# A change to a kernel

A Trainium2 kernel in raw Bass. Each change is traced through the code before it is run; then its result is given, and at the end why.

## The inputs

From the reference program:

~~~python
kernel_name = 'mk_gnn_ffn_d2_gnn_r8_d41df2'
~~~

The reference program's inputs, by name, type and shape:

~~~text
x: float32 [6250, 256]
src: int32 [100000]
dst: int32 [100000]
edge_weight: float32 [100000]
L0_gnn_W0: float32 [256, 256]
L0_gnn_as0: float32 [4, 64]
L0_gnn_ad0: float32 [4, 64]
L0_gnn_b0: float32 [256]
L0_gnn_W1: float32 [256, 256]
L0_gnn_as1: float32 [4, 64]
L0_gnn_ad1: float32 [4, 64]
L0_gnn_b1: float32 [256]
L0_gnn_W2: float32 [256, 256]
L0_gnn_as2: float32 [4, 64]
L0_gnn_ad2: float32 [4, 64]
L0_gnn_b2: float32 [256]
L0_ffn_Wr: float32 [256, 8]
L0_ffn_W1s: float32 [256, 1024]
L0_ffn_b1s: float32 [1024]
L0_ffn_W2s: float32 [1024, 256]
L0_ffn_b2s: float32 [256]
L0_ffn_W1p: float32 [8, 256, 1024]
L0_ffn_b1p: float32 [8, 1024]
L0_ffn_W2p: float32 [8, 1024, 256]
L0_ffn_b2p: float32 [8, 256]
L1_gnn_W1: float32 [256, 256]
L1_gnn_b1: float32 [256]
L1_gnn_W2: float32 [256, 256]
L1_gnn_b2: float32 [256]
L1_ffn_sW1: float32 [256, 256]
L1_ffn_sb1: float32 [256]
L1_ffn_sW2: float32 [256, 128]
L1_ffn_sb2: float32 [128]
L1_ffn_sW3: float32 [128, 256]
L1_ffn_sb3: float32 [256]
L1_ffn_eW1: float32 [4, 256, 128]
L1_ffn_eb1: float32 [4, 128]
L1_ffn_eW2: float32 [4, 128, 64]
L1_ffn_eb2: float32 [4, 64]
L1_ffn_eW3: float32 [4, 64, 256]
L1_ffn_eb3: float32 [4, 256]
L1_ffn_gW: float32 [256, 4]
L1_ffn_gb: float32 [4]
~~~

## The kernel

This version passes the check below. Parts that the changes do not touch are left out, as marked.

~~~python
from contextlib import ExitStack
import numpy as np
import concourse.bass as bass
from concourse import mybir
F32 = mybir.dt.float32
I32 = mybir.dt.int32
U32 = mybir.dt.uint32
BF16 = mybir.dt.bfloat16
ALU = mybir.AluOpType
ACT = mybir.ActivationFunctionType
AX = mybir.AxisListType
P = 128
D = 256
NN = 6250
NE = 100000
NT = -(-NN // P)
# ... lines 17 to 19 left out
H = 4
HD = D // H
# ... lines 22 to 27 left out
GC = GMAX // P
# ... lines 29 to 31 left out
NG = -(-EC // GB)
# ... lines 33 to 45 left out
HB = H * GB
TB = NG * GB
UT = 7
NB = NT // UT
CH = UT * P // 2
assert UT * NB == NT and CH <= 512
E0, F0 = 8, 1024
E1 = 4
# ... lines 54 to 67 left out
    def sb(self, name, shape, dt=F32):
        self.kit.n += 1
        return self.enter_context(self.kit.nc.sbuf_tensor(f"{name}_{self.kit.n}", shape, dt))
    def ps(self, name, shape, dt=F32):
# ... lines 72 to 79 left out
    def sem(self, name):
        self.kit.n += 1
        if not self.sems:
            self.callback(self.zero_sems)
        s = self.kit.nc.alloc_semaphore(f"{name}_{self.kit.n}")
        self.sems.append(s)
        return s
# ... lines 87 to 100 left out
        self.eng, self.sem, self.n = eng, sem, 0
# ... lines 102 to 105 left out
def ds(start, size=1):
    return bass.ds(start, size)
# ... lines 108 to 128 left out
def step_tables(nc, kit, c, a):
    with kit.stage() as st:
        sb, ps, sem = st.sb, st.ps, st.sem
# ... lines 132 to 158 left out
        tmp = sb("tmp", [P, GC])
        un = sb("un", [P, 4])
        cols = sb("cols", [P, 5])
# ... lines 162 to 171 left out
        loaded = sem("loaded")
# ... lines 173 to 183 left out
        turned = sem("turned")
# ... lines 185 to 369 left out
    return pool.indirect_dma_start(c.spread, bass.IndirectOffsetOnAxis(ap=c.first_edge[:, t:t + 1], axis=0),
                                   c.logit[:, t, H:2 * H], None, bounds_check=EP - 1, oob_is_err=False)
def norm_stage(nc, kit, c, a, X, add, outs, want):
    project, turn = want == "project", want != "rows"
    with kit.stage() as st:
        sb, ps, sem = st.sb, st.ps, st.sem
# ... lines 376 to 384 left out
        loaded = st.pool_sem("loaded")
# ... lines 386 to 389 left out
        turned = sem("turned")
        kept = sem("kept")
        rowed = sem("rowed")
        stored = sem("stored")
        passed = [sem(f"passed{k}") for k in range(4)]
        if project:
# ... lines 396 to 400 left out
            spread = st.pool_sem("spread")
# ... lines 402 to 404 left out
        with nc.Block() as block:
# ... lines 406 to 512 left out
            def _(act):
# ... lines 514 to 516 left out
                def part(i, steps):
                    for k in steps:
# ... lines 519 to 523 left out
                        if k < UT:
# ... lines 525 to 528 left out
                            to = xt[:, k, :, :] if project else outs["sbuf"][:, :, ds((i * UT + k) * P, P)]
# ... lines 530 to 551 left out
            if turn:
                @block.tensor
                def _(pe):
# ... lines 555 to 557 left out
                    with pe.Fori(0, NB) as i:
                        for k in range(UT + project):
                            if k < UT:
# ... lines 561 to 566 left out
                                ins.then_inc(turned, 1)
# ... lines 568 to 576 left out
def block_tables(nc, kit, c, a):
    L = len(c.wps)
    with kit.stage() as st:
        sb, ps, sem = st.sb, st.ps, st.sem
# ... lines 581 to 584 left out
        turned = sb("turned", [NG, 2, HB])
        pt = ps("pt", [NG, 2, HB])
        filled, stored, cuts, loaded = sem("filled"), sem("stored"), sem("cuts"), sem("loaded")
# ... lines 588 to 604 left out
        answered = [st.pool_sem(f"answered{i}") for i in range(NB)]
        with nc.Block() as block:
            @block.sync
            def _(sp):
                for k, pen in enumerate((c.pen_fwd, c.pen_bwd)):
                    sp.dma_start(c.pens[k, 0:EP].rearrange("(p j) -> p j", p=P), pen[:, :]).then_inc(stored, 16)
                sp.wait_ge(filled, 3)
                sp.dma_start(c.pens[:, EP:TB * P], far[:, :]).then_inc(stored, 16)
                sp.dma_start(c.d_rows[:, EP:TB * P], none[:, :]).then_inc(loaded, 16)
                sp.wait_ge(stored, 48)
# ... lines 615 to 620 left out
                for h in range(H):
                    for k in range(2):
                        sp.dma_start(c.penT[h * GB:(h + 1) * GB, k, :, :],
                                     c.pens[k, :].rearrange("(m b q) -> b m q", b=GB, q=P)).then_inc(loaded, 16)
                sp.wait_ge(kept, 1)
                for k in range(2):
                    sp.dma_start(c.pass_d[:, k, :], turned[:, k, :]).then_inc(bounced, 16)
                sp.wait_ge(bounced, 32)
            @block.scalar
            def _(act):
                act.wait_ge(clear, 1)
                for l in range(L):
                    act.dma_start(c.wps[l][:, :, 0:D], a[f"L0_gnn_W{l}"].rearrange("(k p) n -> p k n", p=P)
                                  ).then_inc(w_loaded[l], 16)
                    act.dma_start(c.gbiases[l][:, :], a[f"L0_gnn_b{l}"].rearrange("(a n) -> a n", a=1)
                                  .to_broadcast([P, D])).then_inc(w_loaded[l], 16)
# ... lines 637 to 650 left out
            def _(dve):
# ... lines 652 to 684 left out
                dve.wait_ge(loaded, 16 * (2 * H + 1))
                v.tensor_reduce(least[:, :, :], c.penT[:, :, :, :], AX.X, ALU.min).then_inc(reduced, 1)
# ... lines 687 to 691 left out
                v.tensor_copy(turned[:, :, :], pt[:, :, :]).then_inc(kept, 1)
# ... lines 693 to 724 left out
def attention_pass(nc, kit, c, table, accs):
    OWN = -(-EC * H // AW)
    with kit.stage() as st:
        sb, ps, sem = st.sb, st.ps, st.sem
# ... lines 729 to 733 left out
        x, up, top = sb("x", [HB, P]), sb("up", [HB, P]), sb("top", [HB, P])
# ... lines 735 to 752 left out
        turned, ended, rowed, rkept, carried = sem("turned"), sem("ended"), sem("rowed"), sem("rkept"), sem("carried")
# ... lines 754 to 768 left out
        passed = [sem(f"passed{k}") for k in range(4)]
# ... lines 770 to 775 left out
        wide = lambda ap: ap.rearrange("p o (h e) -> p o h e", e=1).to_broadcast([P, 1, H, HD])
        with nc.Block() as block:
            @block.sync
            def _(sp):
                sp.dma_start(own, c.spread.rearrange("(p j) c -> p j c", p=P)).then_inc(re_read, 16)
# ... lines 781 to 813 left out
            def _(dve):
# ... lines 815 to 855 left out
                def differ(tile):
# ... lines 857 to 861 left out
                    v.tensor_tensor(gone[:, :, :], gone[:, :, :], peak[:, :].rearrange("p (o h) -> p o h", o=1)
                                    .to_broadcast([P, 2, H]), ALU.subtract).then_inc(differed, 1)
# ... lines 864 to 876 left out
                def weigh(h, l):
                    r = rows[:, h * GB + l * W:h * GB + l * W + W, 0:D].rearrange("p s (h f) -> p s h f", h=H)
                    w = pw[:, 0, :, l * W:l * W + W].rearrange("p h (s o) -> p s h o", o=1)
                    v.tensor_tensor(r, r, w.to_broadcast([P, W, H, HD]), ALU.mult).then_inc(weighed, 1)
                def hots(q):
                    for j in range(2):
                        dve.wait_ge(stepped, q * 2 + (j + 1))
                        v.tensor_tensor(hot[j][:, :, :],
                                        c.iota[:, 0:P].rearrange("p (o n) -> p o n", o=1).to_broadcast([P, 2, P]),
                                        c.drel[:, ds(q * W + j * 2, 2)].rearrange("p (k o) -> p k o", o=1)
                                        .to_broadcast([P, 2, P]), ALU.is_equal).then_inc(hot_made, 1)
                flat = lambda ap: ap.rearrange("p o d -> p (o d)")
# ... lines 889 to 892 left out
                with dve.Fori(0, NG // 2) as i:
                    for h in range(2):
# ... lines 895 to 908 left out
                        dve.wait_ge(turned, m + 1)
# ... lines 910 to 932 left out
                        v.tensor_copy(old[:, :], flat(accs[:, ds(low), :])).then_inc(saved, 1)
# ... lines 934 to 976 left out
            def _(pe):
# ... lines 978 to 982 left out
                nc.tensor.transpose(pflag, flag[:, :], c.ident[:, :]).then_inc(rows_in, 1)
                pe.wait_ge(rows_out, 1)
                nc.tensor.transpose(pnode, lines[:, 1, 0:P], c.ident[0:H, 0:H]).then_inc(brought, 1)
                ahead = pe.alloc_register()
                pe.reg_load(ahead, c.units[0:1, 1, 0:1])
                with pe.Fori(0, NG // 2) as i:
                    for h in range(2):
# ... lines 990 to 993 left out
                        nc.tensor.transpose(pS[:, :], terms[:, :, :].rearrange("p h b -> p (h b)"), c.ident[:, :]
                                            ).then_inc(turned, 1)
# ... lines 996 to 998 left out
                        nc.tensor.transpose(prow[:, 1, :], top[:, 0:1], c.ident[0:HB, 0:HB]).then_inc(rowed, 1)
# ... lines 1000 to 1002 left out
                        nc.tensor.transpose(pcar[:, 1:2], back[:, 1:HB + 1], c.ident[0:1, 0:1]).then_inc(carried, 1)
# ... lines 1004 to 1032 left out
def edge_pass(nc, kit, c, table, accs):
    with kit.stage() as st:
        sb, ps, sem = st.sb, st.ps, st.sem
# ... lines 1036 to 1043 left out
        saved, added = sem("saved"), sem("added")
# ... lines 1045 to 1052 left out
        passed = [sem(f"passed{k}") for k in range(4)]
# ... lines 1054 to 1057 left out
        with nc.Block() as block:
# ... lines 1059 to 1080 left out
            def _(dve):
# ... lines 1082 to 1089 left out
                def weigh(h, l):
                    r = rows[:, h * GB + l * W:h * GB + l * W + W, :]
                    w = wps[:, h, l * W:l * W + W].rearrange("p (s o) -> p s o", o=1)
                    v.tensor_tensor(r, r, w.to_broadcast([P, W, D]), ALU.mult).then_inc(weighed, 1)
                def hots(q):
                    for j in range(2):
                        dve.wait_ge(stepped, q * 2 + (j + 1))
                        v.tensor_tensor(hot[j][:, :, :],
                                        c.iota[:, 0:P].rearrange("p (o n) -> p o n", o=1).to_broadcast([P, 2, P]),
                                        c.drel[:, ds(q * W + j * 2, 2)].rearrange("p (k o) -> p k o", o=1)
                                        .to_broadcast([P, 2, P]), ALU.is_equal).then_inc(hot_made, 1)
# ... lines 1101 to 1104 left out
                with dve.Fori(0, NG // 2) as i:
                    for h in range(2):
# ... lines 1107 to 1111 left out
                        v.tensor_tensor(accs[:, ds(before), 0:D], accs[:, ds(before), 0:D], old[:, :, :], ALU.add
                                        ).then_inc(added, 1)
                        v.tensor_copy(wps[:, h, :], c.ew[:, ds(m * GB, GB)]).then_inc(copied, 1)
                        dve.wait_ge(added, m + 1)
# ... lines 1116 to 1175 left out
def attention_end(nc, kit, c, table, accs, outs):
    project = "sbuf" not in outs
    with kit.stage() as st:
        sb, ps, sem = st.sb, st.ps, st.sem
        own_row = sb("own_row", [P, NT, D])
        t4, gone = sb("t4", [P, NT, H]), sb("gone", [P, 2, NT, H])
        part = sb("part", [P, 2, NT, H])
# ... lines 1183 to 1188 left out
        loaded = [sem(f"loaded{i}") for i in range(NB)]
        stored = [sem(f"stored{k}") for k in range(UT)]
        own, fin_made, turned = sem("own"), sem("fin_made"), sem("turned")
        differed, exped = sem("differed"), sem("exped")
        kept, prod, hkept = sem("kept"), sem("prod"), sem("hkept")
        spread = st.pool_sem("spread")
        passed = [sem(f"passed{k}") for k in range(4)]
        def ring2(k):
            return UT + max(k - 1, 0)
        with nc.Block() as block:
            if project:
                @block.gpsimd
                def _(pool):
                    for t in range(NT):
                        pool.wait_ge(hkept, t + 1 + UT)
                        first_terms(pool, c, t).then_inc(spread, 16)
                    pool.wait_ge(spread, 16 * NT)
            @block.vector
            def _(dve):
# ... lines 1208 to 1228 left out
                for i in range(NB):
# ... lines 1230 to 1232 left out
                    wide = lambda ap: ap.rearrange("p t (h e) -> p t h e", e=1).to_broadcast([P, UT, H, HD])
                    sums = accs[:, tiles, 0:D]
                    dve.wait_ge(loaded[i], 16)
# ... lines 1236 to 1238 left out
                    v.tensor_tensor(by_head(sums), by_head(sums), wide(part[:, 1, tiles, :]), ALU.mult).then_inc(own, 1)
# ... lines 1240 to 1242 left out
                    for k in range(UT):
                        t = slice(i * UT + k, i * UT + k + 1)
                        bias = c.gbias[:, :].rearrange("p (o d) -> p o d", o=1)
                        if project:
                            dve.wait_ge(turned, i * UT + (k + 1))
                            v.tensor_tensor(fin[:, k:k + 1, :], accs[:, t, 0:D], bias, ALU.add).then_inc(fin_made, 1)
                        else:
                            v.tensor_tensor(outs["sbuf"][:, t, :], accs[:, t, 0:D], bias, ALU.add).then_inc(fin_made, 1)
            if not project:
                @block.sync
                def _(sp):
                    for i in range(NB):
                        sp.dma_start(own_row[:, i * UT:(i + 1) * UT, :], table[i * (UT * P):(i + 1) * (UT * P), 0:D]
                                     .rearrange("(k p) d -> p k d", p=P)).then_inc(loaded[i], 16)
                    for i in range(NB):
                        sp.wait_ge(loaded[i], 16)
                @block.scalar
                def _(act):
                    act.wait_ge(differed, 1)
                    nc.scalar.activation(part[:, :, :, :], gone[:, :, :, :], ACT.Exp).then_inc(exped, 1)
            if project:
                @block.tensor
                def _(pe):
                    pe.sem_inc(turned, UT)
                    pe.sem_inc(prod, UT)
                    with pe.Fori(0, NB) as i:
                        for k in range(UT + 1):
                            if k < UT:
# ... lines 1271 to 1276 left out
                                ins.then_inc(turned, 1)
# ... lines 1278 to 1287 left out
                def _(act):
                    act.wait_ge(differed, 1)
                    nc.scalar.activation(part[:, :, :, :], gone[:, :, :, :], ACT.Exp).then_inc(exped, 1)
                    act.sem_inc(kept, UT)
                    act.sem_inc(hkept, UT)
                    with act.Fori(0, NB) as i:
                        for k in range(UT + 1):
                            if k < UT:
                                act.wait_ge(turned, i * UT + (k + 1 + UT))
                                act.wait_ge(prod, i * UT + (k + 1))
                                act.sem_inc(passed[2], 1)
                                nc.scalar.activation(xt[:, k, :, :], pT[k % 2][:, :, :], ACT.Copy).then_inc(kept, 1)
                            if k:
                                m = k - 1
                                act.wait_ge(prod, i * UT + (m + 1 + UT))
                                act.wait_ge(stored[m], i * 16 + 16)
                                act.sem_inc(passed[2], 1)
                                nc.scalar.activation(hs[:, m, :], pH[m % 2][:, :], ACT.Copy)
                                nc.scalar.activation(c.logit[:, ds(i * UT + m), :].rearrange("p o d -> p (o d)"),
                                                     pH[m % 2][:, D:D + 2 * H], ACT.Copy).then_inc(hkept, 1)
                @block.sync
                def _(sp):
                    for i in range(NB):
                        sp.dma_start(own_row[:, i * UT:(i + 1) * UT, :], table[i * (UT * P):(i + 1) * (UT * P), 0:D]
                                     .rearrange("(k p) d -> p k d", p=P)).then_inc(loaded[i], 16)
                    for k in range(UT):
                        sp.sem_inc(stored[k], 16)
                    with sp.Fori(0, NB) as i:
                        for k in range(UT):
                            sp.wait_ge(hkept, i * UT + (k + 1 + UT))
                            r = ds((i * UT + k) * P, P)
                            sp.dma_start(outs["rows"][r, :], hs[:, k, 0:RW]).then_inc(stored[k], 16)
                    for k in range(UT):
                        sp.wait_ge(stored[k], 16 * NB + 16)
def mix_end(nc, kit, c, acc, table, outs):
    with kit.stage() as st:
        sb, ps, sem = st.sb, st.ps, st.sem
# ... lines 1325 to 1330 left out
        fin_made, turned, kept = sem("fin_made"), sem("turned"), sem("kept")
        prod, hkept, made, squared = sem("prod"), sem("hkept"), sem("made"), sem("squared")
        emb_in = sem("emb_in")
        with nc.Block() as block:
# ... lines 1335 to 1342 left out
            def _(dve):
# ... lines 1344 to 1346 left out
                for t in range(NT + 2):
                    if t < NT:
# ... lines 1349 to 1351 left out
                        dve.wait_ge(turned, t + 1)
# ... lines 1353 to 1365 left out
            def _(pe):
                pe.sem_inc(turned, UT)
                for t in range(NT + 1):
                    k = t % UT
                    if t < NT:
# ... lines 1371 to 1377 left out
                        ins.then_inc(turned, 1)
# ... lines 1379 to 1388 left out
            def _(act):
                act.sem_inc(kept, UT)
                act.sem_inc(squared, 1)
                for t in range(NT + 2):
                    if t < NT:
                        act.wait_ge(turned, UT + t + 1)
                        if t >= UT:
                            act.wait_ge(prod, t - UT + 1)
                        nc.scalar.activation(xt[:, t % UT, :, :], pT[t % 2][:, :, :], ACT.Copy).then_inc(kept, 1)
# ... lines 1398 to 1403 left out
def router(nc, kit, c, xT, wr, E, gbias, at_f, w1, w2, gate):
    with kit.stage() as st:
        sb, ps, sem = st.sb, st.ps, st.sem
# ... lines 1407 to 1416 left out
        prod, kept, turned, put, own = sem("prod"), sem("kept"), sem("turned"), sem("put"), sem("own")
        asked, given, passed = sem("asked"), sem("given"), sem("passed")
        with nc.Block() as block:
            @block.tensor
            def _(pe):
                with pe.Fori(0, NB) as i:
# ... lines 1423 to 1433 left out
                    ins.then_inc(turned, 1)
            @block.vector
            def _(dve):
# ... lines 1437 to 1441 left out
                with dve.Fori(0, NB) as i:
                    dve.wait_ge(prod, i + 1)
                    dve.wait_ge(turned, i + 1)
                    for m in range(2):
                        to = lt[:, m * CH:(m + 1) * CH]
# ... lines 1447 to 1451 left out
                    dve.wait_ge(turned, i + 2)
# ... lines 1453 to 1455 left out
                dve.wait_ge(put, NB + 1)
# ... lines 1457 to 1486 left out
                ch.link(v.tensor_tensor(gate[:, :, :], h, w1[:, :, :].to_broadcast([P, NT, E]), ALU.mult))
                ch.link(v.tensor_tensor(h, iota, at_f[:, :, 1:2].to_broadcast([P, NT, E]), ALU.is_equal))
                ch.link(v.tensor_tensor(h, h, w2[:, :, :].to_broadcast([P, NT, E]), ALU.mult))
                ch.link(v.tensor_tensor(gate[:, :, :], gate[:, :, :], h, ALU.add))
# ... lines 1491 to 1499 left out
def assign_slots(nc, kit, c, pick, slot_i, group_i):
    with kit.stage() as st:
        sb, ps, sem = st.sb, st.ps, st.sem
        row_i, row = sb("row_i", [P, 1], I32), sb("row", [P, 1])
        before = sb("before", [P, P])
# ... lines 1505 to 1517 left out
        with nc.Block() as block:
# ... lines 1519 to 1527 left out
            def _(dve):
                v = nc.vector
                ch = Chain(dve, own)
                iota = c.iota[:, 0:E0].rearrange("p (o e) -> p o e", o=1).to_broadcast([P, NT, E0])
# ... lines 1532 to 1535 left out
                for j in range(2):
                    ch.link(v.tensor_tensor(hit[j][:, :, :], iota, pick[:, :, j:j + 1].to_broadcast([P, NT, E0]),
# ... lines 1538 to 1556 left out
                ch.link(v.tensor_tensor(rank[:, :, :], rank[:, :, :], base[:, :, :].to_broadcast([P, NT, E0]), ALU.add))
                for j in range(2):
                    ch.link(v.tensor_tensor(hit[j][:, :, :], hit[j][:, :, :], rank[:, :, :], ALU.mult))
                    ch.link(v.tensor_reduce(slot[:, :, j], hit[j][:, :, :], AX.X, ALU.add))
                ch.link(v.tensor_copy(slot_i[:, :, :], slot[:, :, :]))
def experts_gelu(nc, kit, c, a, rows, slot_i, group_i, slots_in, slots_out, hT):
    with kit.stage() as st:
        sb, ps, sem = st.sb, st.ps, st.sem
# ... lines 1565 to 1577 left out
        turned = sem("turned")
        xt_put = sem("xt_put")
        up = sem("up")
        bent = sem("bent")
        down = sem("down")
        made = sem("made")
        stored = sem("stored")
        done = sem("done")
        passed = [sem(f"passed{k}") for k in range(5)]
        def experts(eng, body):
            body((0, SHG), 0, 1)
            with eng.Fori(0, E0 // 2) as i:
# ... lines 1590 to 1593 left out
        def load_weights(pool, e, b):
            for to, fr in ((w1[b][:, :, :], a["W1all"][e, :, :].rearrange("o (k p) f -> p (o k) f", p=P)),
                           (w2[b][:, :, :], a["W2all"][e, :, :].rearrange("o (f p) d -> p (o f) d", p=P)),
                           (b1[b][:, :], a["b1all"][e, :, :].rearrange("o p f -> p (o f)")),
                           (b2[b][:, :], a["b2all"][e, :].to_broadcast([P, D]))):
                pool.dma_start(to, fr).then_inc(w_loaded[b], 16)
        with nc.Block() as block:
            @block.gpsimd
            def _(pool):
                load_weights(pool, slice(0, 1), 0)
                load_weights(pool, slice(1, 2), 1)
# ... lines 1605 to 1608 left out
                with pool.Fori(0, E0 // 2 - 1) as i:
# ... lines 1610 to 1614 left out
                load_weights(pool, slice(E0, E0 + 1), 0)
            @block.sync
            def _(sp):
                def load(g):
                    sp.wait_ge(turned, g + 1)
                    sp.dma_start(xg[:, :, :], slots_in[ds(g * GS, GS), :].rearrange("(k p) d -> p k d", p=P)
                                 ).then_inc(got, 16)
                def store(g):
                    sp.wait_ge(made, g + 2)
                    sp.dma_start(slots_out[ds(g * GS, GS), :].rearrange("(k p) d -> p k d", p=P), ys[:, :, :]
                                 ).then_inc(stored, 16)
                sp.sem_inc(stored, 16)
                load(0)
                with sp.Fori(0, SHG - 1) as g:
# ... lines 1629 to 1634 left out
                with sp.Fori(SHG, last) as g:
                    load(g + 1)
                    store(g)
                sp.wait_ge(stored, last * 16 + 16)
# ... lines 1639 to 1641 left out
            def _(pe):
                pe.sem_inc(turned, 1)
                pe.sem_inc(down, 2)
                def turn(g):
# ... lines 1646 to 1649 left out
                    for k in range(2):
                        for j in range(2):
                            ins = nc.tensor.transpose(pT[:, k, j * P:(j + 1) * P], xg[:, j, k * P:(k + 1) * P],
                                                      c.ident[:, :])
                    ins.then_inc(turned, 1)
                def expert(span, b, loads):
                    pe.wait_ge(w_loaded[b], loads * 64)
                    pe.sem_inc(passed[1], 1)
                    with pe.Fori(*span) as g:
                        pe.wait_ge(xt_put, g + 1)
                        for f in range(FT0):
                            pe.wait_ge(bent, g * FT0 + (f + FT0 - 3))
# ... lines 1662 to 1665 left out
                            ins.then_inc(up, 1)
                        turn(g + 1)
                        pe.wait_ge(bent, (g + 2) * FT0)
                        pe.wait_ge(made, g + 1)
                        pe.sem_inc(passed[1], 1)
                        for t in range(2):
# ... lines 1672 to 1674 left out
                            ins.then_inc(down, 1)
# ... lines 1676 to 1678 left out
            def _(act):
                act.sem_inc(bent, FT0)
                def expert(span, b, loads):
                    act.wait_ge(w_loaded[b], loads * 64)
                    act.sem_inc(passed[2], 1)
                    with act.Fori(*span) as g:
                        act.wait_ge(down, g * 2 + 2)
                        for f in range(FT0):
                            act.wait_ge(up, g * FT0 + (f + 1))
                            act.sem_inc(passed[2], 1)
                            nc.scalar.activation(hT[:, f, :], p1[f % 4][:, :], ACT.Gelu, bias=b1[b][:, f:f + 1]
                                                 ).then_inc(bent, 1)
                experts(act, expert)
            @block.vector
            def _(dve):
                v = nc.vector
                dve.sem_inc(made, 1)
                def copy(g):
                    dve.wait_ge(turned, g + 2)
                    dve.sem_inc(passed[3], 1)
                    v.tensor_copy(xt[:, :, :], pT[:, :, :]).then_inc(xt_put, 1)
                def expert(span, b, loads):
                    dve.wait_ge(w_loaded[b], loads * 64)
                    dve.sem_inc(passed[3], 1)
                    with dve.Fori(*span) as g:
                        copy(g + 1)
                        dve.wait_ge(stored, (g + 1) * 16)
                        for t in range(2):
                            dve.wait_ge(down, g * 2 + (3 + t))
# ... lines 1708 to 1714 left out
def combine(nc, kit, c, slot_i, w1, w2, slots_out, X, emb, table):
    R = 4
    with kit.stage() as st:
        sb, sem = st.sb, st.sem
# ... lines 1719 to 1723 left out
        loaded = [sem(f"loaded{k}") for k in range(R)]
        got = [st.pool_sem(f"got{k}") for k in range(R)]
        own, added, varied, rooted = sem("own"), sem("added"), sem("varied"), sem("rooted")
        normed, stored = sem("normed"), sem("stored")
        with nc.Block() as block:
            @block.sync
            def _(sp):
                for t in range(NT):
                    if t >= R:
                        sp.wait_ge(added, t - R + 1)
                    sp.dma_start(shared[:, t % R, :], slots_out[t * P:(t + 1) * P, :]).then_inc(loaded[t % R], 16)
            @block.gpsimd
            def _(pool):
                for t in range(NT):
                    if t >= R:
                        pool.wait_ge(added, t - R + 1)
# ... lines 1740 to 1743 left out
            @block.scalar
            def _(act):
                for i in range(NB):
                    act.wait_ge(varied, i + 2)
                    nc.scalar.activation(std[:, :], mv[:, :, 1], ACT.Sqrt, bias=eps[:, :]).then_inc(rooted, 1)
                    act.wait_ge(normed, (i + 1) * UT)
                    act.dma_start(table[i * UT * P:(i + 1) * UT * P, :].rearrange("(k p) d -> p k d", p=P),
                                  emb[:, i * UT:(i + 1) * UT, :]).then_inc(stored, 16)
                act.wait_ge(stored, 16 * NB)
            @block.vector
            def _(dve):
                v = nc.vector
                ch = Chain(dve, own)
                v.memset(eps[:, :], LN_EPS).then_inc(varied, 1)
                def add(t):
                    dve.wait_ge(loaded[t % R], (t // R + 1) * 16)
                    ch.link(v.tensor_tensor(X[:, t, :], X[:, t, :], shared[:, t % R, :], ALU.add))
                    dve.wait_ge(got[t % R], (t // R + 1) * 32)
                    ch.link(v.scalar_tensor_tensor(out=X[:, t, :], in0=routed[:, t % R, 0, :], scalar=w1[:, t, :],
                                                   in1=X[:, t, :], op0=ALU.mult, op1=ALU.add))
                    v.scalar_tensor_tensor(out=X[:, t, :], in0=routed[:, t % R, 1, :], scalar=w2[:, t, :],
                                           in1=X[:, t, :], op0=ALU.mult, op1=ALU.add).then_inc(added, 1)
                for i in range(NB):
                    tiles = range(i * UT, (i + 1) * UT)
                    for t in tiles:
                        add(t)
                    dve.wait_ge(added, tiles.stop)
                    for k, t in enumerate(tiles):
                        ins = v.bn_stats(stats[:, k, :], X[:, t, :])
                    ch.link(ins)
                    for k in range(UT):
                        ins = v.bn_aggr(mv[:, k, :], stats[:, k, :])
                    ins.then_inc(varied, 1)
                    dve.wait_ge(rooted, i + 1)
                    ch.link(v.reciprocal(rstd[:, :], std[:, :]))
                    for k, t in enumerate(tiles):
                        v.tensor_scalar(emb[:, t, :], X[:, t, :], mv[:, k, 0:1], rstd[:, k:k + 1],
                                        ALU.subtract, ALU.mult).then_inc(normed, 1)
                    dve.wait_ge(normed, tiles.stop)
def experts_relu(nc, kit, c, a, xT, gate, X, out):
# ... lines 1784 to 1828 stand in the diff
                    o = i * UPS
                    def bank(u):
                        pe.wait_ge(bent, o + (1 + max(u - 3, 0)))
                        return p1[u % 4]
# ... lines 1833 to 1872 stand in the diff
                                to, fr = h1[:, j, cols], pb[:, 0:CH]
                                bias = sb1[:, j:j + 1] if j < 2 else eb1[:, j - 2:j - 1]
# ... lines 1875 to 1906 stand in the diff
    with kit.stage() as st:
        loaded = st.sem("loaded")
        with nc.Block() as block:
            @block.sync
            def _(sp):
                for to, fr in pairs:
                    sp.dma_start(to, fr).then_inc(loaded, 16)
                sp.wait_ge(loaded, 16 * len(pairs))
def program(nc, a, out):
    kit = Kit(nc)
    c = Consts()
    def dram(name, shape, dt=F32):
        return nc.dram_tensor(name, shape, dt).ap()
    c.t_dst = dram("t_dst", [TROWS, P], I32)
    c.spread = dram("spread", [EP, H])
# ... lines 1922 to 1927 stand in the diff
    emb = dram("emb", [NP, D])
    with kit.stage() as whole:
        c.ident, c.ones = whole.sb("ident", [P, P]), whole.sb("ones", [P, P])
        c.iota = whole.sb("iota", [P, P + 1])
        c.idx = whole.sb("idx", [P, IDXC], I32)
        c.ew = whole.sb("ew", [P, NG * GB])
        c.drel = whole.sb("drel", [P, GMAX])
        c.units = whole.sb("units", [1, 4, P], I32)
        c.steps = whole.sb("steps", [1, 2 * P], I32)
        accs = whole.sb("accs", [P, NT, AW])
        X = accs[:, :, 0:D]
        with kit.stage() as gat:
            c.far_i = gat.sb("far_i", [P, P], I32)
            c.first_edge = gat.sb("first_edge", [P, NT], I32)
            c.goes_on = gat.sb("goes_on", [P, EC])
            c.pen_fwd = gat.sb("pen_fwd", [P, EC])
            c.pen_bwd = gat.sb("pen_bwd", [P, EC])
            c.edge_pen = gat.sb("edge_pen", [P, 3])
            c.wps = [gat.sb(f"wp{l}", [P, 2, D + 2 * H]) for l in range(3)]
            c.gbiases = [gat.sb(f"gbias{l}", [P, D]) for l in range(3)]
            c.logit = gat.sb("logit", [P, NT, 2 * H])
            c.last = gat.sb("last", [P, EC])
            c.node = gat.sb("node", [P, NT])
            c.to_next = gat.sb("to_next", [P, P])
            c.bound = gat.sb("bound", [P, 2, NT + 1])
            constants(nc, kit, c)
            step_tables(nc, kit, c, a)
            c.penT = gat.sb("penT", [HB, 2, NG, P])
            c.dT = gat.sb("dT", [HB, NG, P])
            block_tables(nc, kit, c, a)
            c.wp = c.wps[0]
            norm_stage(nc, kit, c, a, None, "input", {"rows": table[0]}, "project")
            for layer in range(3):
                attention_pass(nc, kit, c, table[layer % 2], accs)
                c.wp, c.gbias = c.wps[min(layer + 1, 2)], c.gbiases[layer]
                outs = ({"rows": table[(layer + 1) % 2]} if layer < 2
                        else {"sbuf": X})
                attention_end(nc, kit, c, table[layer % 2], accs, outs)
        with kit.stage() as rest:
            xT = rest.sb("xT", [P, 2, NP])
            gate = rest.sb("gate", [P, NT, E1])
            gw, gb = rest.sb("gw", [P, 2, E1]), rest.sb("gb", [E1, 1])
            with kit.stage() as st:
                with kit.stage() as moe:
# ... lines 1972 to 1977 left out
                    norm_stage(nc, kit, c, a, X, "input", {"sbuf": xT, "rows": slots_in, "rows_sb": rows}, "both")
# ... lines 1979 to 1983 left out
                    combine(nc, kit, c, slot_i, w1, w2, slots_out, X, rows, emb)
# ... lines 1985 to 1988 left out
                loads(nc, kit, [
                    (w[:, 0:2, :], a["W1T"].rearrange("(k p) n -> p k n", p=P)),
                    (w[:, 2:4, :], a["W2T"].rearrange("(k p) n -> p k n", p=P)),
                    (c.gbias[:, :], a["L1_gnn_b1"].rearrange("(o n) -> o n", o=1).to_broadcast([P, D])),
                    (b[:, :], a["L1_gnn_b2"].rearrange("(o n) -> o n", o=1).to_broadcast([P, D])),
# ... lines 1994 to 2001 left out
                norm_stage(nc, kit, c, a, X, "scaled", {"sbuf": xT, "adds": rows, "scale": sumsq}, "turned")
            with kit.stage() as st:
                router(nc, kit, c, xT, gw, E1, gb, st.sb("pick", [P, NT, 2]), st.sb("w1", [P, NT, 1]),
                       st.sb("w2", [P, NT, 1]), gate)
            experts_relu(nc, kit, c, a, xT, gate, X, out)
def add_into(nc, kit, to, ap):
    with kit.stage() as st:
        done = st.sem("done")
        with nc.Block() as block:
            @block.vector
            def _(dve):
                nc.vector.tensor_tensor(to, to, ap, ALU.add).then_inc(done, 1)
# ... lines 2014 to 2026 left out
def kernel(**inputs):
# ... lines 2028 to 2041 left out
    v["L1_ffn_eb1"], v["L1_ffn_eb2"] = v["L1_ffn_eb1"].T, v["L1_ffn_eb2"].T
    v["L1_ffn_gb"] = v["L1_ffn_gb"].reshape(E1, 1)
# ... lines 2044 to 2048 left out
    for name, x in v.items():
        arrays[f"in_{name}"] = np.ascontiguousarray(x)
        aps[name] = nc.dram_tensor(f"in_{name}", x.shape, mybir.dt.from_np(x.dtype), kind="ExternalInput").ap()
# ... lines 2052 to 2055 left out
~~~

## The check

Each version is built for the chip and then run in the instruction-level simulator with its race detector on. The run must end, and the outputs must be finite and agree with the reference within bounds. A version can fail by a data race, a semaphore race, a deadlock, NaN or inf, wrong values, a read of memory that it has not written, or a refusal by the build. The simulator fills memory that was never written with NaN and refuses most reads of bytes that still belong to an earlier tile. The race detector takes semaphore waits and drains, with what follows from them, as order. Queue order serves between TensorE's matmuls and transposes, except in the row-tile case below; on another engine it does not order a compute instruction's write after an earlier compute instruction's read, whatever the distance. It also counts as data races, when nothing orders them, two engines on one PSUM bank and 32-partition quadrant, reads included; two matmuls from different row tiles of one tiling mode into one bank and quadrant; and two Pool instructions in which different Q7 cores both read or both write the same 16 partitions, the cores being counted from each operand's start partition. A wait on an engine's compute instruction covers its earlier compute instructions. Most reads of SBUF or PSUM bytes last written under another tensor's name are refused, padding included.

## Change 1, to the kernel above

~~~diff
--- before.py
+++ after.py
@@ -1784,45 +1784,76 @@
     with kit.stage() as st:
         sb, ps, sem = st.sb, st.ps, st.sem
         sw1, sw2, sw3 = sb("sw1", [P, 2, D]), sb("sw2", [P, 2, P]), sb("sw3", [P, D])
-        ew1, ew2, ew3 = sb("ew1", [P, E1, 2, P]), sb("ew2", [P, E1, 64]), sb("ew3", [64, E1, D])
+        ew1, ew2, ew3 = sb("ew1", [P, E1, 2, P]), sb("ew2", [P, E1, P]), sb("ew3", [P, 2, D])
         sb1, sb2, sb3 = sb("sb1", [P, 2]), sb("sb2", [P, 1]), sb("sb3", [P, D])
-        eb1, eb2, eb3 = sb("eb1", [P, E1]), sb("eb2", [64, E1]), sb("eb3", [P, E1, D])
+        eb1, eb2, eb3 = sb("eb1", [P, E1]), sb("eb2", [P, 2]), sb("eb3", [P, E1, D])
         h1 = sb("h1", [P, 6, UT * P])
         h2 = sb("h2", [P, UT * P])
-        g2 = sb("g2", [64, E1, UT * P])
-        tmp = sb("tmp", [P, 5, D])
+        g2 = sb("g2", [P, 2, UT * P])
+        wide = [sb(f"wide{b}", [P, 2, UT, P]) for b in range(2)]
+        gate_t = [sb(f"gate_t{k}", [n, P]) for k, n in enumerate((P, NT * E1 - P))]
         p1 = [ps(f"p1{k}", [P, 512]) for k in range(4)]
         p3 = [ps(f"p3{k}", [P, 512]) for k in range(4)]
-        loaded, up, bent, down, tmp_made, added, stored = (sem(x) for x in (
-            "loaded", "up", "bent", "down", "tmpm", "added", "stored"))
-        UPS = 2 * (6 + 5)
-        NL = 12
+        loaded, up, bent, down, added, stored = (sem(x) for x in (
+            "loaded", "up", "bent", "down", "added", "stored"))
+        emptied, turned, flat, gates_out, gated, biased = (sem(x) for x in (
+            "emptied", "turned", "flat", "gates_out", "gated", "biased"))
+        spread = [sem(f"spread{b}") for b in range(2)]
+        passed = [sem(f"passed{k}") for k in range(3)]
+        UPS = 2 * (6 + 3)
+        NL = 16
         with nc.Block() as block:
             @block.sync
             def _(sp):
+                sp.wait_ge(emptied, 1)
                 for to, fr in (
                         (sw1[:, :, :], a["L1_ffn_sW1"].rearrange("(k p) f -> p k f", p=P)),
                         (sw2[:, :, :], a["L1_ffn_sW2"].rearrange("(k p) f -> p k f", p=P)),
                         (sw3[:, :], a["L1_ffn_sW3"]),
                         (ew1[:, :, :, :].rearrange("p e k f -> p (e k) f"),
                          a["L1_ffn_eW1"].rearrange("e (k p) f -> p (e k) f", p=P)),
-                        (ew2[:, :, :], a["L1_ffn_eW2"].rearrange("e p f -> p e f")),
-                        (ew3[:, :, :], a["L1_ffn_eW3"].rearrange("e p f -> p e f")),
+                        (ew2[:, 0:E1:2, 0:64], a["L1_ffn_eW2"][0:E1:2, :, :].rearrange("e p f -> p e f")),
+                        (ew2[:, 1:E1:2, 64:P], a["L1_ffn_eW2"][1:E1:2, :, :].rearrange("e p f -> p e f")),
+                        (ew3[0:64, :, :], a["L1_ffn_eW3"][0:E1:2, :, :].rearrange("e p f -> p e f")),
+                        (ew3[64:P, :, :], a["L1_ffn_eW3"][1:E1:2, :, :].rearrange("e p f -> p e f")),
                         (sb1[:, :], a["L1_ffn_sb1"]),
                         (sb2[:, :], a["L1_ffn_sb2"]),
                         (sb3[:, :], a["L1_ffn_sb3"].rearrange("(o d) -> o d", o=1).to_broadcast([P, D])),
                         (eb1[:, :], a["L1_ffn_eb1"]),
-                        (eb2[:, :], a["L1_ffn_eb2"]),
                         (eb3[:, :, :].rearrange("p e d -> p (e d)"),
                          a["L1_ffn_eb3"].rearrange("(o e) d -> o (e d)", o=1).to_broadcast([P, E1 * D]))):
                     sp.dma_start(to, fr).then_inc(loaded, 16)
-                with sp.Fori(0, NB) as i:
-                    sp.wait_ge(added, (i + 1) * UT * 5)
-                    sp.dma_start(out[ds(i * UT * P, UT * P), :].rearrange("(k p) d -> p k d", p=P),
-                                 X[:, ds(i * UT, UT), :]).then_inc(stored, 16)
+                for o in range(2):
+                    sp.dma_start(eb2[o * 64:o * 64 + 64, :], a["L1_ffn_eb2"][:, o:E1:2], allow_slow_non_contiguous=True
+                                 ).then_inc(loaded, 16)
+                sp.wait_ge(flat, 2)
+                for k in range(2):
+                    sp.dma_start(c.gates[k * P:k * P + gate_t[k].shape[0], :], gate_t[k][:, :]).then_inc(gates_out, 16)
+                sp.wait_ge(gates_out, 32)
+                per_head = c.gates.rearrange("(t k o) q -> o k t q", k=2, o=2)
+                def gates(i):
+                    for o in range(2):
+                        for k in range(2):
+                            sp.dma_start(wide[i % 2][o * 64:o * 64 + 64, k, :, :],
+                                         per_head[o:o + 1, k, i * UT:(i + 1) * UT, :].to_broadcast([64, UT, P])
+                                         ).then_inc(spread[i % 2], 16)
+                for i in range(2):
+                    gates(i)
+                for i in range(NB):
+                    if i < NB - 2:
+                        sp.wait_ge(gated, (i + 1) * 4)
+                        gates(i + 2)
+                    sp.wait_ge(added, (i + 1) * UT + 1)
+                    sp.dma_start(out[i * UT * P:(i + 1) * UT * P, :].rearrange("(k p) d -> p k d", p=P),
+                                 X[:, i * UT:(i + 1) * UT, :]).then_inc(stored, 16)
                 sp.wait_ge(stored, 16 * NB)
             @block.tensor
             def _(pe):
+                flat_gate = gate[:, :, :].rearrange("p t e -> p (t e)")
+                for k in range(2):
+                    n = gate_t[k].shape[0]
+                    ins = nc.tensor.transpose(p3[k][0:n, 0:P], flat_gate[:, k * P:k * P + n], c.ident[:, :])
+                ins.then_inc(turned, 1)
                 pe.wait_ge(loaded, NL * 16)
                 pe.sem_inc(down, 1)
                 with pe.Fori(0, NB) as i:
@@ -1833,40 +1864,48 @@
                     for m in range(2):
                         cols = slice(m * CH, (m + 1) * CH)
                         for f in range(6):
-                            pb = bank(m * 11 + f)
+                            pb = bank(m * 9 + f)
                             for k in range(2):
                                 w = sw1[:, k, f * P:(f + 1) * P] if f < 2 else ew1[:, f - 2, k, :]
                                 ins = nc.tensor.matmul(pb[:, 0:CH], w, xT[:, k, ds(i * UT * P + m * CH, CH)],
                                                        start=(k == 0), stop=(k == 1))
                             ins.then_inc(up, 1)
-                        pb = bank(m * 11 + 6)
-                        pe.wait_ge(bent, o + (m * 11 + 7))
+                        pb = bank(m * 9 + 6)
+                        pe.wait_ge(bent, o + (m * 9 + 7))
                         for k in range(2):
                             ins = nc.tensor.matmul(pb[:, 0:CH], sw2[:, k, :], h1[:, k, cols],
                                                    start=(k == 0), stop=(k == 1))
                         ins.then_inc(up, 1)
-                        for e in range(E1):
-                            pb = bank(m * 11 + 7 + e)
-                            nc.tensor.matmul(pb[0:64, 0:CH], ew2[:, e, :], h1[:, 2 + e, cols],
-                                             start=True, stop=True).then_inc(up, 1)
+                        for e in range(2):
+                            pb = bank(m * 9 + 7 + e)
+                            for k in range(2):
+                                ins = nc.tensor.matmul(pb[:, 0:CH], ew2[:, e * 2 + k, :], h1[:, 2 + e * 2 + k, cols],
+                                                       start=(k == 0), stop=(k == 1))
+                            ins.then_inc(up, 1)
                     for t in range(UT):
-                        pe.wait_ge(bent, o + (12 if (t + 1) * P <= CH else 23))
-                        for e in range(5):
-                            j = t * 5 + e
-                            pe.wait_ge(tmp_made, i * (5 * UT) + (1 + max(j - 3, 0)))
-                            lhs = h2[:, t * P:(t + 1) * P] if e == 0 else g2[:, e - 1, t * P:(t + 1) * P]
-                            rhs = sw3[:, :] if e == 0 else ew3[:, e - 1, :]
-                            nc.tensor.matmul(p3[j % 4][:, 0:D], lhs, rhs, start=True, stop=True).then_inc(down, 1)
+                        pe.wait_ge(gated, i * 4 + (2 if (t + 1) * P <= CH else 4))
+                        pe.wait_ge(added, i * UT + (1 + max(t - 3, 0)))
+                        pe.sem_inc(passed[0], 1)
+                        of = slice(t * P, (t + 1) * P)
+                        nc.tensor.matmul(p3[t % 4][:, 0:D], h2[:, of], sw3[:, :], start=True, stop=False)
+                        for e in range(2):
+                            ins = nc.tensor.matmul(p3[t % 4][:, 0:D], g2[:, e, of], ew3[:, e, :],
+                                                   start=False, stop=(e == 1))
+                        ins.then_inc(down, 1)
             @block.scalar
             def _(act):
+                act.wait_ge(turned, 1)
+                for k in range(2):
+                    n = gate_t[k].shape[0]
+                    nc.scalar.activation(gate_t[k][:, :], p3[k][0:n, 0:P], ACT.Copy).then_inc(flat, 1)
                 act.wait_ge(loaded, NL * 16)
                 act.sem_inc(bent, 1)
                 with act.Fori(0, NB) as i:
-                    act.wait_ge(down, i * (5 * UT) + 1)
+                    act.wait_ge(down, i * UT + 1)
                     for m in range(2):
                         cols = slice(m * CH, (m + 1) * CH)
-                        for j in range(11):
-                            u = m * 11 + j
+                        for j in range(9):
+                            u = m * 9 + j
                             act.wait_ge(up, i * UPS + (u + 1))
                             pb = p1[u % 4]
                             if j < 6:
@@ -1875,32 +1914,38 @@
                             elif j == 6:
                                 to, fr, bias = h2[:, cols], pb[:, 0:CH], sb2[:, :]
                             else:
-                                to, fr, bias = g2[:, j - 7, cols], pb[0:64, 0:CH], eb2[:, j - 7:j - 6]
+                                to, fr, bias = g2[:, j - 7, cols], pb[:, 0:CH], eb2[:, j - 7:j - 6]
                             nc.scalar.activation(to, fr, ACT.Relu, bias=bias).then_inc(bent, 1)
             @block.vector
             def _(dve):
                 v = nc.vector
+                v.memset(ew2[:, :, :], 0.0).then_inc(emptied, 1)
+                dve.sem_inc(added, 1)
                 dve.wait_ge(loaded, NL * 16)
-                dve.sem_inc(tmp_made, 1)
-                with dve.Fori(0, NB) as i:
+                dve.wait_ge(flat, 2)
+                for i in range(NB):
+                    for t in range(i * UT, (i + 1) * UT):
+                        for e in range(5):
+                            if e == 0:
+                                ins = v.tensor_tensor(X[:, t, :], X[:, t, :], sb3[:, :], ALU.add)
+                            else:
+                                dve.wait_ge(biased, t * 5 + e)
+                                ins = v.scalar_tensor_tensor(out=X[:, t, :], in0=eb3[:, e - 1, :],
+                                                             scalar=gate[:, t, e - 1:e], in1=X[:, t, :],
+                                                             op0=ALU.mult, op1=ALU.add)
+                            ins.then_inc(biased, 1)
+                    for m in range(2):
+                        for e in range(2):
+                            dve.wait_ge(bent, i * UPS + (1 + m * 9 + 8 + e))
+                            dve.wait_ge(spread[i % 2], (i // 2 + 1) * 64)
+                            part = g2[:, e, m * CH:(m + 1) * CH]
+                            scales = wide[i % 2][:, e, :, :].rearrange("p t q -> p (t q)")
+                            v.tensor_tensor(part, part, scales[:, m * CH:(m + 1) * CH], ALU.mult).then_inc(gated, 1)
                     for t in range(UT):
-                        n = ds(i * UT + t)
-                        x = X[:, n, :].rearrange("p o d -> p (o d)")
-                        for e in range(5):
-                            j = t * 5 + e
-                            dve.wait_ge(down, i * (5 * UT) + (j + 2))
-                            b = sb3[:, :] if e == 0 else eb3[:, e - 1, :]
-                            v.tensor_tensor(tmp[:, e, :], p3[j % 4][:, 0:D], b, ALU.add).then_inc(tmp_made, 1)
-                            dve.wait_ge(tmp_made, i * (5 * UT) + (j + 2))
-                            if j:
-                                dve.wait_ge(added, i * (5 * UT) + j)
-                            if e == 0:
-                                ins = v.tensor_tensor(x, x, tmp[:, e, :], ALU.add)
-                            else:
-                                ins = v.scalar_tensor_tensor(out=x, in0=tmp[:, e, :],
-                                                             scalar=gate[:, n, e - 1:e].rearrange("p o e -> p (o e)"),
-                                                             in1=x, op0=ALU.mult, op1=ALU.add)
-                            ins.then_inc(added, 1)
+                        n = i * UT + t
+                        dve.wait_ge(down, n + 2)
+                        dve.wait_ge(biased, n * 5 + 5)
+                        v.tensor_tensor(X[:, n, :], X[:, n, :], p3[t % 4][:, 0:D], ALU.add).then_inc(added, 1)
 class Consts:
     pass
 def loads(nc, kit, pairs):
@@ -1922,6 +1967,7 @@
     c.pens = dram("pens", [2, TB * P])
     c.d_rows = dram("d_rows", [H, TB * P])
     c.pass_d = dram("pass_d", [NG, 2, HB])
+    c.gates = dram("gates", [NT * E1, P])
     slots_in, slots_out = (dram(n, [(MAXG + 1) * GS, D]) for n in ("slots_in", "slots_out"))
     c.slots_in, c.slots_out = slots_in, slots_out
     table = [dram(f"table{k}", [NP, RW]) for k in range(2)]
~~~

### Trace

1. The diff in order.
   - Tiles: `ew2` is now [128,4,128], `ew3` [128,2,256], `eb2` [128,2] and `g2` [128,2,896]. `wide` (two tiles) and `gate_t` (128 and 68 partitions) are new, and `tmp` goes.
   - Semaphores: `tmp_made` goes. `emptied`, `turned`, `flat`, `gates_out`, `gated`, `biased`, `spread` and `passed` arrive. `UPS` goes from 22 to 18 and `NL` from 12 to 16.
   - Sync: it waits on `emptied`, has a changed load list and two `eb2` loads, takes the gates through `c.gates` into `wide`, and has an unrolled store loop.
   - Tensor: two transposes into `p3[0]` and `p3[1]`, paired second-layer matmuls, and a three-matmul accumulation in `p3[t % 4]`.
   - Scalar: two copies into `gate_t`, and 9 units per half.
   - Vector: a memset of `ew2`, the bias terms, the gate multiplies, and one add per tile.
   - `program`: a DRAM tensor `c.gates` of [196,128].

2. Shapes of the gate path. NT is 49 and E1 is 4, so NT * E1 = 196 and `gate_t` has n = 128 and 68. The second transpose reads `flat_gate[:, 128:196]` and writes `p3[1][0:68, 0:128]`, with `c.ident` at [128,128]. These are legal shapes: SBUF operands, PSUM output. `gate` was filled by `router` in an earlier block. Row t*4+e of `c.gates` holds the gate of expert e for tile t. With `"(t k o) q -> o k t q"`, e = 2k+o, and `wide[b][o*64:...]` at index k gets expert 2k+o. This agrees with `g2` below.

3. Does the order of the gate path hold? Scalar waits `turned` for 1, and that increment is on the second transpose, so both are done. Scalar gives `flat` two increments. Sync waits `flat` for 2 and writes 128 and 68 rows (196 in all), each with 16 on `gates_out`, and waits for 32. Only then do `gates(0)` and `gates(1)` read `c.gates`. Every DRAM row read was written, and the full count means the data landed, as the Trainium skill's DMA page states. Nothing open here.

4. Is `ew2` fully written before use? `v.memset(ew2[:, :, :], 0.0).then_inc(emptied, 1)` comes before sync's `sp.wait_ge(emptied, 1)`, so the two loads overwrite zeros in order. Even experts occupy columns 0:64, odd ones 64:128. The matmul pair `ew2[:, e * 2 + k, :]` over k = 0, 1 accumulates expert 2e into partitions 0-63 and 2e+1 into 64-127, the other half adding zero. `eb2[o*64...]` takes columns o, o+2, so column e is expert 2e+o. `ew3[0:64, e]` is expert 2e and `ew3[64:128, e]` is 2e+1. The algebra is right.

5. The loads against `NL`. Three engines stand on one count:
   `pe.wait_ge(loaded, NL * 16)`, `act.wait_ge(loaded, NL * 16)`, `dve.wait_ge(loaded, NL * 16)`, with `NL = 16`, so 256.
   Who increments `loaded`? First the loop `sp.dma_start(to, fr).then_inc(loaded, 16)`. Its pairs are: `sw1` (1), `sw2` (2), `sw3` (3), `ew1` (4), `ew2` even (5), `ew2` odd (6), `ew3` lower (7), `ew3` upper (8), `sb1` (9), `sb2` (10), `sb3` (11), `eb1` (12), `eb3` (13). The `eb2` pair is a removed line.
   Then `for o in range(2)` adds `eb2` twice: 14 and 15. The sum is 15 * 16 = 240.

6. Could another increment make up the 16? In the old list the count was `sw1`, `sw2`, `sw3`, `ew1`, `ew2`, `ew3`, `sb1`, `sb2`, `sb3`, `eb1`, `eb2`, `eb3` = 12, which matches the old `NL = 12`. The edit splits `ew2`, `ew3` and `eb2` in two, each adding one: 15, not 16. The hunks cover lines 1784-1828, 1833-1872 and 1875-1906 of the old file, and the lines 1829-1832 and 1873-1874 between them are printed. None has a `sem_inc(loaded, ...)`. The DMAs for `c.gates` go to `gates_out`, those for `wide` to `spread`. `loaded` in other stages is a separate semaphore. So `loaded` ends at 240 and all three waits for 256 stay shut.

7. What does each engine do then? Tensor finishes the two transposes and stops. Scalar finishes its two copies and stops. Vector finishes the memset and `dve.sem_inc(added, 1)` and stops. Sync runs through the loads, the gate bounce and `gates(0)`, `gates(1)`, then stops at `sp.wait_ge(gated, 4)`, since vector never multiplies. No engine can move.

8. Could something be met before that stop? `p3[0]` and `p3[1]` are written by tensor, then read by scalar behind `turned`: no bank conflict. `gate_t` is read by DMA behind `flat`. `wide` is written by DMA into fresh tiles. `X` is not touched. The 64-partition starts are quadrant aligned. The strided `eb2` load carries `allow_slow_non_contiguous=True`. Per partition, `wide` adds 14336 bytes, `gate_t` 1024 and `ew2` 1024, against 7168 from `g2`, 5120 from `tmp` and 2048 from `ew3`: about 2 KiB of growth. The whole total cannot be formed from the printed lines. PSUM keeps eight banks.

9. The remaining places, briefly. Units per half are 6+1+2 = 9, and `UPS = 18` agrees. `gated` makes 4 per trip, and `bent` waits reach 1+9+8+1 = 19 for i = 0, matching the initial 1 plus 18. `spread` waits 64 per use, four DMAs of 16. `added` starts at 1 and grows 7 per trip, so `(i + 1) * UT + 1` fits. `p3[t % 4]` reuse waits on `added` three tiles back, but for t = 0 to 3 at a new trip it waits for `i * UT + 1`, which is all earlier tiles. These are sound and never reached.

10. Weighing. The only fault found is the count: 15 loads give 240 and three engines wait for 256. It is certain on every schedule, and nothing earlier was seen to fail. The forecast is a hang in `experts_relu`, with tensor, scalar and vector waiting on `loaded` and sync on `gated`.

Verdict before the run: it deadlocks (chance of passing: 3 in 100).

### Result

The version deadlocked.

~~~text
DeadlockException: Deadlock detected!
simulate(): machine quiescent with 5 timeline(s) still parked — deadlock:
  The program has branches, so an instruction said to be still to come may never run.
  Core 0: DVE is stuck at I-16795 (EventSemaphore, just before kernel.py:1930): loaded_766 (Sem215) is 240 and must be >= 256. Everything found on this core that adds to it has run; SP I-16459 (DMACopy, kernel.py:1827) is the last in program order.
  Core 0: ACT is stuck at I-16703 (EventSemaphore, just after kernel.py:1900): loaded_766 (Sem215) is 240 and must be >= 256. Everything found on this core that adds to it has run; SP I-16459 (DMACopy, kernel.py:1827) is the last in program order.
  Core 0: PE is stuck at I-16517 (EventSemaphore, just after kernel.py:1855): loaded_766 (Sem215) is 240 and must be >= 256. Everything found on this core that adds to it has run; SP I-16459 (DMACopy, kernel.py:1827) is the last in program order.
  Core 0: PL is stuck at I-17481 (EventSemaphore, just before kernel.py:96): barrier_Pool_Activation_PE_DVE_SP_gather (Sem96) is 0 and must be >= 4. ACT I-17472 (Drain) would add 1, but comes 43 instructions after I-16703, where ACT is stuck; 7 more instructions would add to it.
  Core 0: SP is stuck at I-16473 (DMACopy, kernel.py:1837): gated_776 (Sem225) is 0 and must be >= 4. DVE I-16861 (TensorTensor, kernel.py:1943) would add 1, but comes 37 instructions after I-16795, where DVE is stuck; 27 more instructions would add to it.
~~~

## Trying a fix

Steps 5 and 6 already found it: `loaded_766` is 240, the 15 loads counted there, while DVE, ACT and PE must see 256 from `NL = 16`. SP's missing `gated_776` follows from DVE's stop. The repair needs the true count; no transfer is missing.

~~~diff
--- before.py
+++ after.py
@@ -1802,5 +1802,5 @@
         passed = [sem(f"passed{k}") for k in range(3)]
         UPS = 2 * (6 + 3)
-        NL = 16
+        NL = 15
         with nc.Block() as block:
             @block.sync
~~~

All three waits become 240, the full total of the 15 transfers, so each opens only when every load has landed. No space is added. The risk is a second fault in the main loop, which has not yet run. Recounting gives 18 `bent`, 4 `gated`, 7 `down`, 7 `added` and 35 `biased` per trip, with `wide` refilled only behind `gated`, and the expert order agrees throughout. A pass is likely. Chance of passing: 92 in 100.

The patched version passed the check.

The pass confirms that 240 is the full sum and that the parts behind the three waits, which had not run before, hold in the simulator; the patched version was not run on a chip. The patch cures the fault: it adds no order and gives up no part of the change. The printed lines of this stage show no other wait that uses `NL`.

## Why change 1 failed

A wait for at least a count never passes when the count is above the sum of all its increments. The rule comes from the code and the message. Before the change, one list issued all 12 loads and `NL` was 12, so the full count stood for every load. The Trainium skill's page on debugging hangs lists unsatisfiable semaphore waits as a cause, so a chip would hang too (not run).

The trace in hindsight. The forecast of a deadlock was right. Step 5 decided it, step 6 ruled out another increment, and step 7 placed the engines where the message finds them.

Step 9 has false words: "waits on `added` three tiles back". The wait is `i * UT + (1 + max(t - 3, 0))`, and `added` starts at 1, so it covers tile t - 4, four back. Its "all earlier tiles" for t = 0 to 3 holds only for tiles of earlier trips. Neither touches the verdict.

The pass of the patched version, which differs only in `NL`, bears out for the simulator what steps 2 to 4 found sound, and shows that the SBUF total which step 8 could not form fits.

To carry over. When an edit splits, merges, adds or removes loads that share one completion semaphore, recount every increment, those outside the main list included, against the constant that the waits multiply.
